# Three graph attention layers with linear attention mixing and routed experts

A Trainium2 kernel in raw Bass, and a series of changes to it. Each change is traced through the code, then its result is given.

For each of three layers the kernel walks 49 tiles of 128 destination nodes, and each tile walks its edge slots of 512 edges, held as four chunks of 128. SP loads batches of edge lists into `meta` and `dstb`, and the Pool queue gathers source rows of `table[l]` into a ring of four slots in `gat`. PE selects the destination terms into `uv_p`, the vector engine adds the gathered terms to form logits, ACT takes their exponentials, and PE sums the weighted messages in PSUM. Between the slot loops each tile runs side work in five parts: a linear attention over all nodes in layers 0 and 1, and the expert network in the last layer. Counting semaphores such as `slot_done`, `gathered`, `uv_ready`, `logit_ready` and `mix_free` order the engines.

## The inputs

The reference program's inputs, by name, type and shape:

~~~text
x: float32 [6250, 256]
src: int32 [200000]
dst: int32 [200000]
L0_gnn_W: float32 [3, 256, 256]
L0_gnn_al: float32 [3, 8, 32]
L0_gnn_ar: float32 [3, 8, 32]
L0_gnn_b: float32 [3, 256]
L0_mix_Wq: float32 [256, 256]
L0_mix_Wkv: float32 [512, 256]
L0_mix_Wproj: float32 [256, 256]
L0_mix_bproj: float32 [256]
L0_ffn_gamma: float32 [256]
L0_ffn_beta: float32 [256]
L0_ffn_Wr: float32 [256, 8]
L0_ffn_br: float32 [8]
L0_ffn_W1: float32 [8, 256, 512]
L0_ffn_b1: float32 [8, 512]
L0_ffn_W2: float32 [8, 512, 256]
L0_ffn_b2: float32 [8, 256]
~~~

## The kernel

This version passes the check below. Parts that the changes do not touch are left out, as marked.

~~~python
import numpy as np
import concourse.bass as bass
from concourse import mybir
from contextlib import ExitStack
F32 = mybir.dt.float32
BF16 = mybir.dt.bfloat16
I32 = mybir.dt.int32
U32 = mybir.dt.uint32
U16 = mybir.dt.uint16
ALU = mybir.AluOpType
ACT = mybir.ActivationFunctionType
AX = mybir.AxisListType
P = 128
N = 6250
E = 200000
C = 256
H = 8
D = C // H
LAYERS = 3
NT = -(-N // P)
NP = NT * P
CH = 4
SLOT = CH * P
RING = 4
LISTS = 2 * RING
BATCH = 4
LEAST = 5
CTL = 11
BLK = P + P // D
THIRD = 21846
CELL = 64
SHIFT = (SLOT // CELL).bit_length() - 1
CELLS = 32
EP = CELLS * CELL * P
NO_NODE = 65535
SLOTS_MAX = EP // SLOT + LISTS
TOTAL_MAX = NT * SLOTS_MAX
ROUNDS = TOTAL_MAX // P + 9
BIG = 4096
EXT = C + 3 * H
MSG = H * (D + 1)
ROW = MSG + 2 * H
UV = 2 * H
PARTS = 3
EXPERTS = 8
HID = 512
HB = HID // P
SLOPE = 0.2
LEAK = 0.01
EPS = 1e-5
R_LOGIT, R_MAX, R_INDEX, R_D, R_T, R_W12, R_W = 0, 8, 16, 24, 28, 32, 40
SAFE = 60.0
LOW = -1e30
K_ID, K_IOTA, K_BASE, K_VALID, K_CELL, K_CINV, K_TRI, K_LAST, K_MASK, K_ONE, K_NODE = (
# ... lines 55 to 57 left out
K_PREV = K_NODE + NT + 1
K_NEXT = K_PREV + NT
K_ALL = K_NEXT + NT
# ... lines 61 to 78 left out
def build(nc, a, out):
    es = ExitStack()
    with es:
        def sb(name, shape, dt=F32):
            return es.enter_context(nc.sbuf_tensor(name, shape, dt))
        def sem(name):
            return es.enter_context(nc.semaphore(name))
        table = [nc.dram_tensor(f"table{l}", (NP, ROW), F32).ap() for l in range(LAYERS)]
        xnT_d = nc.dram_tensor("xnT_d", (NT, P, C), F32).ap()
        qT_d = nc.dram_tensor("qT_d", (NT, P, C), F32).ap()
        ctl_d = nc.dram_tensor("ctl_d", (NT, CTL), I32).ap()
        row_lists = nc.dram_tensor("row_lists", (ROUNDS * P * SLOT * 2,), I32).ap()
        dst_lists = nc.dram_tensor("dst_lists", (ROUNDS * P * SLOT,), U16).ap()
        dst16_d = nc.dram_tensor("dst16_d", (EP,), U16).ap()
# ... lines 93 to 164 left out
        def by_head(x):
            return x.rearrange("p (h d) -> p h d", h=H)
        bank = [es.enter_context(nc.psum_tensor(f"bank{i}", [P, 512], F32)) for i in range(8)]
# ... lines 168 to 170 left out
        q_psum = bank[1][:, 0:C]
        tp = hp = bank[3]
        ex_p = bank[4][:, 0:CH * H].rearrange("p (c h) -> p c h", h=H)
        turned_p = (bank[6], bank[7]), (bank[0], bank[1])
        first_tp, first_hp = (tp, bank[2]), (bank[4], bank[5])
        bias_p = y_psum[1][:, C:2 * C]
        x_in, k_in, w_in, d_in, late_in, experts_in = map(sem, ("x_in", "k_in", "w_in", "d_in", "late_in", "experts_in"))
        ext_ready, var_ready, std_ready, flags_ready, flagsT_ready, slots_ready, sums_ready, ctl_ready = map(
            sem, ("ext_ready", "var_ready", "std_ready", "flags_ready", "flagsT_ready", "slots_ready", "sums_ready",
                  "ctl_ready"))
        turn_taken = sem("turn_taken")
        mask_ready, offset_ready, at_written, rows_in, rows_real, rows_turned, rows_whole, rows_kept, lists_kept = map(
            sem, ("mask_ready", "offset_ready", "at_written", "rows_in", "rows_real", "rows_turned", "rows_whole",
# ... lines 184 to 209 left out
        f_var, f_std = sem("f_var"), sem("f_std")
        f_xn, f_tp, f_xT, f_lg, f_d, f_t, f_w, f_wT_p, f_wT, f_h, f_g, f_y, f_yd, f_acc = map(
            sem, ("f_xn", "f_tp", "f_xT", "f_lg", "f_d", "f_t", "f_w", "f_wT_p", "f_wT", "f_h", "f_g",
                  "f_y", "f_yd", "f_acc"))
        f_out = sem("f_out")
        ROWS = [[16 * (NT // 2 + 2), 16 * (NT // 2 + 1)]] + [[16 * (NT + 1), 0]] * (LAYERS - 1)
        LATE = 6
        AHEAD = LISTS
        block = es.enter_context(nc.Block())
        def tile_slots(eng, T, columns=(3, 9)):
            row = ctl[0:1, bass.ds(T, 1), columns[0]:columns[1]].rearrange("a b c -> a (b c)")
            _, values = nc.values_load_multi_w_load_instructions(row, engines=[eng.engine], min_val=0, max_val=TOTAL_MAX)
            return values
        def tile_loads(eng, T):
            row = ctl[0:1, bass.ds(T, 1), 0:5].rearrange("a b c -> a (b c)")
            _, values = nc.values_load_multi_w_load_instructions(row, engines=[eng.engine], min_val=0, max_val=EP - SLOT)
            return values
        def ring_rounds(eng):
            return eng.value_load(ctl[0:1, 0:1, 10:11].rearrange("a b c -> a (b c)"), min_val=NT // LISTS, max_val=TOTAL_MAX // LISTS)
        def exact_asked(eng, l):
            eng.wait_ge(ctl_in, 16)
            eng.wait_ge(span_ready, l + 1)
            return eng.value_load(span_flag, min_val=0, max_val=1)
        @block.sync
        def _(sp):
            sp.dma_start(dcell, a["dst"].rearrange("(p a b) -> p a b", p=P, b=CELL)).then_inc(d_in, 16)
            sp.dma_start(kc[:], a["consts"]).then_inc(k_in, 16)
            for l in range(LAYERS):
                sp.dma_start(wext[:, l, :, 0:C], a["W"][l].rearrange("(k p) c -> p k c", p=P)).then_inc(w_in, 16)
            sp.dma_start(albc, a["al"].rearrange("(a l) c -> a l c", a=1).to_broadcast([P, LAYERS, C])).then_inc(w_in, 16)
            sp.dma_start(arbc, a["ar"].rearrange("(a l) c -> a l c", a=1).to_broadcast([P, LAYERS, C])).then_inc(w_in, 16)
            sp.dma_start(res[:], a["x"].rearrange("(t p) c -> p t c", p=P)).then_inc(x_in, 16)
            for dst, src in ((b_bc[:], a["b"].rearrange("(a l) c -> a l c", a=1).to_broadcast([P, LAYERS, C])),
                             (bproj[:], a["bproj"].rearrange("(a c) -> a c", a=1).to_broadcast([P, C])),
                             (br[:], a["br"].rearrange("(a c) -> a c", a=1).to_broadcast([P, EXPERTS])),
                             (wqT[:], a["wqT"].rearrange("(k p) c -> p k c", p=P)),
                             (wkvT[:], a["wkvT"].rearrange("(k p) c -> p k c", p=P)),
                             (wpT[:], a["wpT"].rearrange("(k p) c -> p k c", p=P))):
                sp.dma_start(dst, src).then_inc(late_in, 16)
            sp.wait_ge(d16_ready, 1)
            sp.dma_start(dst16_d.rearrange("(p e) -> p e", p=P), d16).then_inc(d16_out, 16)
            sp.wait_ge(ctl_ready, 1)
            sp.dma_start(ctl_d, ismall[0:NT, 16:16 + CTL]).then_inc(ctl_out, 16)
            sp.wait_ge(ctl_out, 16)
# ... lines 254 to 266 left out
            for l in range(LAYERS):
                def edges_of(g, start, first):
                    return nc.s_assert_within(start + (g - first) * SLOT, 0, EP - SLOT,
                                              skip_runtime_bounds_check_because="a tile's slots end inside the padding")
# ... lines 271 to 278 left out
                turned_lists = row_lists.rearrange("(r p k f) -> r p k f", p=P, k=P // BATCH, f=BATCH * CH * 2)
                def load_batch(b):
                    half = (b % 2) * BATCH
                    sp.dma_start(meta[:, bass.ds(half, BATCH), :, :].rearrange("p s c w -> p (s c w)"),
                                 turned_lists[bass.ds(b // (P // BATCH), 1), :, bass.ds(b % (P // BATCH), 1), :].rearrange("r p k f -> p (r k f)")
                                 ).then_inc(meta_in[l], 16)
                    sp.dma_start(dstb[:, bass.ds(half, BATCH), :].rearrange("p s e -> p (s e)"),
                                 dst_lists[bass.ds(b * (BATCH * SLOT), BATCH * SLOT)].rearrange("(a e) -> a e", a=1).to_broadcast([P, BATCH * SLOT])
                                 ).then_inc(meta_in[l], 16)
                if l == 0:
                    sp.wait_ge(lists_kept, 1)
                    rounds = ring_rounds(sp)
                sp.wait_ge(slot_done[l], BATCH - 1)
                load_batch(0)
                sp.wait_ge(meta_in[l], 32)
                sp.sem_inc(list_ready[l], BATCH - 1)
                if l == 0:
                    load_batch(1)
                    sp.wait_ge(meta_in[l], 64)
                    sp.sem_inc(list_ready[l], BATCH)
                    for dst, src in ((w1[:, :, :, :], a["W1"].rearrange("e (k p) h -> p e k h", p=P)),
                                     (w2[:, :, :, :], a["W2"].rearrange("e (k p) c -> p e k c", p=P)),
                                     (b1[:], a["b1"]), (b2[:], a["b2"]), (gb[:], a["gb"]),
                                     (wr[:], a["Wr"].rearrange("(k p) c -> p k c", p=P))):
                        sp.dma_start(dst, src).then_inc(experts_in, 16)
                with sp.Fori(2 if l == 0 else 1, LISTS // BATCH * rounds + 1) as b:
                    sp.wait_ge(slot_done[l], BATCH * b + (BATCH - 1))
                    sp.sem_inc(turn_taken, 1)
                    load_batch(b)
                    sp.wait_ge(meta_in[l], 32 * b + 32)
                    sp.sem_inc(list_ready[l], BATCH)
            sp.wait_ge(f_out, 16 * (NT + 2))
        @block.gpsimd
        def _(pool):
# ... lines 313 to 323 left out
            def keep_destinations(i, j):
                pool.dma_start(dst_lists[bass.ds((4 * i + j) * (P * SLOT), P * SLOT)].rearrange("(p w) -> p w", p=P), dstb[:, j, :]).then_inc(rows_kept, 16)
# ... lines 326 to 338 left out
                pool.wait_ge(rows_kept, pool.snap(128 * i + 128))
                pool.sem_inc(turn_taken, 1)
            pool.sem_inc(lists_kept, 1)
            for l in range(LAYERS):
                def gather_row(m, r, c, s_done):
                    pool.indirect_dma_start(gat[:, r, c, :], None, table[l],
                                            bass.IndirectOffsetOnAxis(meta[:, m, c, 0:1].bitcast(U32), 0)
                                            ).then_inc(s_done, 16)
                def announce(r, turn):
                    pool.wait_ge(slot_in[l][r], 16 * CH * turn)
                    pool.sem_inc(gathered[l], 1)
                for b in range(len(row_out[l])):
                    if ROWS[l][b]:
                        pool.wait_ge(row_out[l][b], ROWS[l][b])
                with pool.If(exact_asked(pool, l) > 0), pool.Fori(0, NT) as T:
                    shift, first, _, _, last, _ = tile_slots(pool, T)
                    with pool.Fori(first, last + 1) as g:
                        pool.wait_ge(seg_meta[l], 16 * (g + shift))
                        pool.sem_inc(turn_taken, 1)
                        for c in range(CH):
                            gather_row(0, 0, c, seg_rows[l])
                pool.wait_ge(list_ready[l], 1)
                pool.wait_ge(slot_done[l], AHEAD)
                for c in range(CH):
                    gather_row(1, 1, c, slot_in[l][1])
                with pool.Fori(0, rounds) as i:
                    for j in range(LISTS):
                        m, before, r = (j + 2) % LISTS, (j + 1) % RING, (j + 2) % RING
                        if m % BATCH == 0:
                            pool.wait_ge(list_ready[l], LISTS * i + j + 2)
                            pool.sem_inc(turn_taken, 1)
                        pool.wait_ge(slot_done[l], LISTS * i + (j + 2 + AHEAD - RING))
                        pool.sem_inc(turn_taken, 1)
                        for c in range(CH):
# ... lines 373 to 377 left out
        def _(act):
            def row_copy(T, b, l, turn, psum):
# ... lines 380 to 382 left out
                act.activation(hrow[:, b, MSG:ROW], psum[:, C:C + UV], ACT.Copy)
                act.activation(eler[:, bass.ds(T, 1), :].rearrange("p a c -> p (a c)"), psum[:, C:EXT], ACT.Copy).then_inc(hp_free[l], 1)
            for b in range(2):
                act.sem_inc(row_out[0][b], 16)
# ... lines 387 to 389 left out
            def deviations(T, count, turn):
                act.wait_ge(var_ready, turn)
                act.activation(rstd[:, bass.ds(T, count)], rstd[:, bass.ds(T, count)], ACT.Sqrt).then_inc(std_ready, 1)
            deviations(0, 3, 1)
            def first_copy(T, b, turn):
                act.wait_ge(xT_out[b], 16 * turn)
                act.wait_ge(xT_psum, T + 1)
                act.activation(xT[:, b, :, :].rearrange("p a b -> p (a b)"), first_tp[b][:, 0:C], ACT.Copy).then_inc(xT_ready, 1)
            first_copy(0, 0, 1)
            def first_pair(i):
                first_copy(2 * i + 1, 1, i + 1)
                row_copy(2 * i, 0, 0, i + 1, first_hp[0])
                first_copy(2 * i + 2, 0, i + 2)
                row_copy(2 * i + 1, 1, 0, i + 1, first_hp[1])
# ... lines 404 to 410 left out
            def deviation(T):
                act.wait_ge(f_var, T + 1)
                act.activation(deviate, deviate, ACT.Sqrt).then_inc(f_std, 1)
# ... lines 414 to 419 left out
            def to_features(T):
                act.wait_ge(f_tp, T + 1)
                for c in range(2):
                    act.activation(xT[:, 0, c, :], tp[:, c * P:(c + 1) * P], ACT.Identity,
                                   bias=gb[:, 2 + c:3 + c], scale=gb[:, c:c + 1]).then_inc(f_xT, 1)
            def router_tanh(T):
                act.wait_ge(f_d, T + 1)
                act.activation(rt[:, R_T:R_T + 1], rt[:, R_D:R_D + 1], ACT.Tanh, scale=0.5).then_inc(f_t, 1)
            def weights_copy(T):
                act.wait_ge(f_wT_p, T + 1)
                act.activation(wT, hp[0:EXPERTS, P:2 * P], ACT.Copy).then_inc(f_wT, 1)
            def store_tile(T):
                act.wait_ge(f_acc, T + 1)
# ... lines 433 to 435 left out
            for l in range(LAYERS):
# ... lines 437 to 442 left out
                def warm_exp():
                    act.drain()
                    act.activation(warm[:, 1:2], warm[:, 0:1], ACT.Exp)
                def weigh(n):
                    act.wait_ge(logit_ready[l], n)
                    act.activation(ex_p, lg[:], ACT.Exp).then_inc(ex_ready[l], 1)
                def turned(T):
                    act.wait_ge(xoT_psum[l], T + 1)
                    act.activation(xT[:, 0, :, :].rearrange("p a b -> p (a b)"), tp[:, 0:C], ACT.Copy).then_inc(xoT_ready[l], 1)
                def next_rows(T):
                    row_copy(T, 0, l + 1, T + 1, hp)
                    act.drain()
                    act.dma_start(table[l + 1][bass.ds(T * P, P), :], hrow[:, 0, :]).then_inc(row_out[l + 1][0], 16)
                def pairs(T, after):
                    shift, first, end1, end2, last, _ = tile_slots(act, T)
                    n0, n1, n2, n3 = (act.snap(v + shift) for v in (first, end1, end2, last))
                    weigh(n0)
                    after(0)
                    with act.Fori(n0 + 1, n1) as n:
                        weigh(n)
                    after(1)
                    with act.Fori(n1, n2) as n:
                        weigh(n)
                    after(2)
                    with act.Fori(n2, n3) as n:
                        weigh(n)
                    after(3)
                    weigh(n3)
                    after(4)
                def tile(T, previous):
                    def after(part):
                        if part == 1 and previous is not None:
                            turned(previous)
                        if part == 2:
                            if l == 0:
                                act.wait_ge(mix_psum, T + 1)
                                act.wait_ge(mix_free, T + 1)
                                act.activation(vx[:, 0:C], bank[5][:, C:2 * C], ACT.Copy)
                                act.activation(neg[:, 0:C], bank[5][:, 0:C], ACT.Relu, scale=-1.0)
                                act.activation(neg[:, C:2 * C], q_psum, ACT.Relu, scale=-1.0)
                            if previous is not None:
                                next_rows(previous)
                            if l == 0:
                                load_input((T + 1) % NT)
                                act.drain()
                                act.activation(epos, neg, ACT.Exp, scale=-1.0).then_inc(exp_ready, 1)
                            if l == 1:
                                act.wait_ge(at_psum, T + 1)
                                load_queries((T + 1) % NT)
                        if part == 3 and l == 1:
                            act.wait_ge(atT_psum, T + 1)
                            act.activation(ats, bank[7][:, 0:C], ACT.Copy).then_inc(ats_ready, 1)
                        if part == 4 and l == 0:
                            act.wait_ge(kq_ready, T + 1)
                            act.dma_start(qT_d[bass.ds(T, 1), :, :].rearrange("a p c -> (a p) c"), kq[:, C:2 * C]).then_inc(q_out, 16)
                    pairs(T, after)
                def experts(part, T, following, done, paired):
                    if part == 0 and T is not None:
                        gelu(T, 0)
                        gelu(T, 1)
                    if part == 1:
                        if done is not None:
                            store_tile(done)
                        if T is not None:
                            router_tanh(T)
                        if T is not None:
                            gelu(T, 2)
                            gelu(T, 3)
                        if following is not None:
                            deviation(following)
                    if part == 2 and T is not None:
                        gelu(T, 4)
                        gelu(T, 5)
                    if part == 3 and T is not None:
                        weights_copy(T)
                        gelu(T, 6)
                        gelu(T, 7)
                    if part == 4 and following is not None:
                        to_features(following)
                    if paired:
                        warm_exp()
                def last_tile(T, expert, following, done):
                    pairs(T, lambda part: experts(part, expert, following, done, True))
                def load_input(T):
                    act.dma_start(xnTs.rearrange("p b n -> p (b n)"),
                                  xnT_d[bass.ds(T, 1), :, :].rearrange("a p c -> (a p) c")).then_inc(xnT_in, 16)
                def load_queries(T):
                    act.dma_start(qTs.rearrange("p b n -> p (b n)"),
                                  qT_d[bass.ds(T, 1), :, :].rearrange("a p c -> (a p) c")).then_inc(qT_in, 16)
                if l == 0:
                    act.activation(warm[:, 0:1], zb[:, 0:1], ACT.Copy)
# ... lines 534 to 537 left out
                    load_queries(0)
                if l + 1 < LAYERS:
                    tile(0, None)
                    with act.Fori(1, NT) as T:
                        tile(T, T - 1)
                    turned(NT - 1)
                    next_rows(NT - 1)
                    act.wait_ge(xnT_in if l == 0 else qT_in, 16 * (NT + 1))
                else:
                    act.wait_ge(experts_in, 16 * LATE)
                    act.sem_inc(f_out, 16)
                    act.sem_inc(f_out, 16)
                    warm_exp()
                    last_tile(0, None, None, None)
                    last_tile(1, None, 0, None)
                    last_tile(2, 0, 1, None)
# ... lines 554 to 560 left out
                if l == 0:
                    act.wait_ge(q_out, 16 * (NT + 1))
        @block.vector
        def _(dve):
            dve_v = nc.vector
            def res_tile(T):
                return res[:, bass.ds(T, 1), :].rearrange("p a c -> p (a c)")
            dve.wait_ge(k_in, 16)
            dve.wait_ge(d_in, 16)
            lo, hi = small[:, 0:CELLS], small[:, 32:32 + CELLS]
            dve_v.tensor_reduce(lo, dcell, AX.X, ALU.min)
# ... lines 572 to 575 left out
            NC = NT * CELLS
# ... lines 577 to 667 left out
            dve_v.tensor_copy(out_ctl[:, 6:7], third[:, 1:2]).then_inc(ctl_ready, 1)
            dve.wait_ge(w_in, 16 * (LAYERS + 2))
            hv = hit[:, 0:LAYERS * 2 * C].rearrange("p (l k c) -> p l k c", l=LAYERS, k=2)
            hr = hit[:, 0:LAYERS * 2 * C].rearrange("p (l h d) -> p l h d", l=LAYERS * 2, h=H)
# ... lines 672 to 709 left out
            def real_rows(j):
                dve_v.tensor_copy(kept_rows[:, j, :], kept_rows[:, j, :].bitcast(I32)).then_inc(rows_real, 1)
# ... lines 712 to 785 left out
            def out_tile(T):
                return yacc[:, bass.ds(T % 2, 1), :].rearrange("p a c -> p (a c)")
            def gather_expert(T, e):
# ... lines 789 to 791 left out
                dve_v.scalar_tensor_tensor(out_tile(T), y_psum[e % 2][:, 0:C], rt[:, R_W + e:R_W + e + 1],
                                           res_tile(T) if e == 0 else out_tile(T), ALU.mult, ALU.add).then_inc(f_yd, 1)
                dve.drain()
            def finish_tile(T):
# ... lines 796 to 800 left out
            def experts(part, T, following):
                if part == 0 and T is not None:
                    largest_two(T)
                if part == 1 and T is not None:
                    weights(T)
                    gather_expert(T, 0)
                    gather_expert(T, 1)
                if part == 2:
                    if following is not None:
                        normalise(following)
                    if T is not None:
                        gather_expert(T, 2)
                        gather_expert(T, 3)
                if part == 3 and T is not None:
                    gather_expert(T, 4)
                    gather_expert(T, 5)
                if part == 4 and T is not None:
                    gather_expert(T, 6)
# ... lines 819 to 893 left out
                dve_v.tensor_tensor(rest, rest, part[1], ALU.subtract)
                dve.drain()
                dve_v.tensor_copy(part[2], rest).then_inc(uvb_ready, 1)
            dve_v.memset(uvb[:, NT, :, :], 0.0)
            for l in range(LAYERS):
                dve.wait_ge(hp_free[l], NT + (2 if l == 0 else 1))
                if l == 0:
                    dve.wait_ge(lists_kept, 1)
                reference_logits(l)
                dve.drain()
                dve.sem_inc(slot_done[l], AHEAD)
                dve.sem_inc(selT_ready[l], AHEAD)
                dve.sem_inc(agg_done[l], 1)
                dve.sem_inc(acc_free[l], 1)
# ... lines 908 to 910 left out
                if l == 0:
                    dve.wait_ge(late_in, 16 * LATE)
                    dve_v.tensor_tensor(b_bc[:, 2, :], b_bc[:, 2, :], bproj[:], ALU.add)
                def selectT(g, T, done):
                    dve.wait_ge(list_ready[l], g)
                    dve_v.tensor_scalar(selT[:], dstb[:, bass.ds(g % LISTS, 1), :].rearrange("p a e -> p (a e)"),
                                        node[:, bass.ds(T, 1)], None, ALU.is_equal).then_inc(done, 1)
                selectT(1, 0, selT_first)
                def rows_of(g):
                    return gat[:, bass.ds(g % RING, 1), :, :].rearrange("p a c w -> p (a c) w")
                def logits(T, g, n, g_next, T_next, opening=False):
                    dve.wait_ge(uv_ready[l], n)
                    dve_v.tensor_reduce(lg2[:], uv_p[:, 0:CH * PARTS * UV].rearrange("p (c k w) -> p c w k", k=PARTS, w=UV), AX.X, ALU.add)
                    dve.drain()
                    if opening:
                        dve_v.tensor_scalar(iota_t[:], iota, base[:, bass.ds(T, 1)], None, ALU.add)
                    dve.wait_ge(gathered[l], g)
                    dve_v.tensor_tensor(lg2[:], rows_of(g)[:, :, MSG:ROW], lg2[:], ALU.add)
                    dve.drain()
                    dve_v.tensor_tensor(lg[:], lg2[:, :, 0:H], lg2[:, :, H:UV], ALU.max).then_inc(logit_ready[l], 1)
                    selectT(g_next, T_next, selT_ready[l])
                def messages(g, n):
# ... lines 933 to 951 left out
                def activate(T):
# ... lines 953 to 957 left out
                    else:
# ... lines 959 to 964 left out
                        dve_v.tensor_scalar(deviate, bag[:, 0, 1:2], 1.0 + EPS, EPS * EPS, ALU.mult, ALU.add).then_inc(f_var, 1)
                def pairs(T, previous, after):
                    shift, first = tile_slots(dve, T, (3, 5))
                    n_first = dve.snap(first + shift)
                    logits(T, first, n_first, first + 1, T, True)
                    messages(first, n_first)
                    if l + 1 < LAYERS:
                        end1, end2, last, g_next, unshared = tile_slots(dve, T, (5, 10))
                    if previous is not None:
                        divide(previous, n_first)
                    select(first, n_first, tile_first[l])
                    if l + 1 == LAYERS:
                        end1, end2, last, g_next, unshared = tile_slots(dve, T, (5, 10))
                    if previous is not None:
                        if l + 1 < LAYERS:
                            activate(previous)
                        else:
                            dve.drain()
                        dve.sem_inc(turn_taken, 1)
                        with dve.Fori(unshared, first + 2):
                            dve.sem_inc(slot_done[l], 1)
                    else:
                        dve.drain()
                        dve.sem_inc(slot_done[l], 1)
                    after(0)
                    for part, (begin, end) in enumerate(((first + 1, end1), (end1, end2), (end2, last))):
                        with dve.Fori(begin, end) as g:
                            n = dve.snap(g + shift)
                            logits(T, g, n, g + 1, T)
                            messages(g, n)
                            select(g, n, slot_done[l])
                        after(1 + part)
                    n_last = dve.snap(last + shift)
                    logits(T, last, n_last, g_next, T + 1)
                    messages(last, n_last)
                    select(last, n_last, tile_last[l])
                    after(4)
# ... lines 1002 to 1009 left out
                                        den.unsqueeze(3).to_broadcast([P, 2, P // D, D]), ALU.mult).then_inc(at_ready, 1)
                def attended(T):
                    dve.wait_ge(o_psum, T + 1)
                    dve_v.tensor_tensor(res_tile(T), res_tile(T), bank[6][:, 0:C], ALU.add).then_inc(o_free, 1)
                def tile(T, previous):
                    def after(part):
                        if l == 0 and part == 3:
                            dve.wait_ge(mix_free, T + 1)
                            dve.wait_ge(q_out, 16 * (T + 1))
                            dve.wait_ge(exp_ready, T + 1)
                            dve_v.tensor_copy(vx[:, C:C + 1], valid[:, bass.ds(T, 1)])
                            dve_v.scalar_tensor_tensor(kq[:, 0:C], bank[5][:, 0:C], 0.0, epos[:, 0:C], ALU.max, ALU.add)
                            dve_v.scalar_tensor_tensor(kq[:, C:2 * C], q_psum, 0.0, epos[:, C:2 * C], ALU.max, ALU.add).then_inc(kq_ready, 1)
                        if l == 1 and part == 1 and previous is not None:
                            attended(previous)
                        if l == 1 and part == 2:
                            attend(T)
                    pairs(T, previous, after)
# ... lines 1028 to 1031 left out
                    shift, _, _, _, last, _ = tile_slots(dve, NT - 1)
                    divide(NT - 1, dve.snap(last + shift + 1))
                    activate(NT - 1)
                    if l == 1:
                        attended(NT - 1)
                else:
                    dve.wait_ge(experts_in, 16 * LATE)
                    dve.sem_inc(f_yd, 2)
                    def last_tile(T, expert, following, done):
                        def after(part):
                            if part == 0 and done is not None:
                                finish_tile(done)
                            experts(part, expert, following)
                            if part == 1 and following is not None:
                                activate(following)
                        pairs(T, following, after)
# ... lines 1048 to 1071 left out
        def _(pe):
            pe.wait_ge(k_in, 16)
            pe.wait_ge(flags_ready, 1)
            fl = small[:, 128:128 + 2 * NT].rearrange("p (w t) -> p w t", w=2)
            pe.matmul(tp[0:NT, 0:P], fl[:, 0, :], ident, start=True, stop=True)
            pe.matmul(tp[0:NT, P:2 * P], fl[:, 1, :], ident, start=True, stop=True).then_inc(flagsT_ready, 1)
            pe.wait_ge(ranges_ready, 1)
            pe.matmul(tp[0:NT, 258:259], kc[0:NT, K_PREV:K_PREV + NT], small[0:NT, 238:239], start=True, stop=True).then_inc(prev_ready, 1)
            pe.wait_ge(slots_ready, 1)
            held = small[0:NT, 239:242]
            pe.matmul(tp[0:NT, 260:263], kc[0:NT, K_TRI:K_TRI + NT], held, start=True, stop=True)
            pe.matmul(tp[0:NT, 263:266], ones[0:NT, 0:NT], held, start=True, stop=True)
            pe.matmul(tp[0:NT, 266:269], kc[0:NT, K_NEXT:K_NEXT + NT], held, start=True, stop=True).then_inc(sums_ready, 1)
            pe.wait_ge(ctl_ready, 1)
            pe.wait_ge(ext_ready, 1)
# ... lines 1087 to 1089 left out
            with pe.Fori(0, (ring_rounds(pe) + 65) // 64) as i:
                for j in range(4):
                    pe.wait_ge(mask_ready, pe.snap(4 * i + (j + 1)))
                    pe.matmul(tp[:, 272:274], sel[0:NT, 0, :], small[0:NT, 0:2], start=True, stop=True).then_inc(offset_ready, 1)
                for j in range(4):
                    pe.wait_ge(rows_real, pe.snap(4 * i + (j + 1)))
# ... lines 1096 to 1100 left out
            def project(T, l, b, hp, s_before=None):
                pe.wait_ge(hp_free[l], T + 1)
                for k in range(2):
                    last = pe.matmul(hp[:, 0:EXT], xT[:, b, k, :], wext[:, l, k, :], start=(k == 0), stop=(k == 1))
                    if k == 0 and s_before is not None:
                        last.then_inc(s_before, 1)
                last.then_inc(h_done[l], 1)
            def turn_tile(src, s_done, tp=tp):
                pe.transpose(tp[:, 0:P], src[:, 0:P], ident)
                pe.transpose(tp[:, P:2 * P], src[:, P:C], ident).then_inc(s_done, 1)
            def first(T, b):
                pe.wait_ge(xn_ready, T + 2)
# ... lines 1113 to 1121 left out
            project(NT - 1, 0, 0, first_hp[0])
            def zeros(dst, start, stop):
                return pe.matmul(dst, zb[:, 0:P], zb[:, 0:dst.shape[1]], start=start, stop=stop)
            def turn_next(T):
                pe.wait_ge(f_xn, T + 1)
                turn_tile(xn[:, 1, :], f_tp)
# ... lines 1128 to 1132 left out
            def turn_weights(T):
                pe.wait_ge(f_w, T + 1)
                pe.matmul(hp[0:EXPERTS, P:2 * P], rt[:, R_W:R_W + EXPERTS], ident, start=True, stop=True).then_inc(f_wT_p, 1)
            def up(e):
                for k in range(HB):
# ... lines 1138 to 1156 left out
            def experts(part, T, following):
                if part == 0 and T is not None:
                    up(2)
                    down(T, 1)
                    up(3)
                if part in (1, 2) and T is not None:
                    down(T, 2 * part)
                    up(2 * part + 2)
                    if part == 2:
                        turn_weights(T)
                    down(T, 2 * part + 1)
                    up(2 * part + 3)
                if part == 3 and T is not None:
                    down(T, 6)
                    down(T, 7)
                if part == 3 and following is not None:
                    if T is not None:
                        pe.wait_ge(f_wT, T + 1)
                    turn_next(following)
            for l in range(LAYERS):
                pe.wait_ge(extremes, l + 1)
                pe.matmul(tp[0:2 * H, 0:P], small[:, 0:2 * H], ident, start=True, stop=True).then_inc(extremesT, 1)
                pe.wait_ge(spread, l + 1)
                pe.matmul(tp[:, 0:2 * H], ones[0:2 * H, :], small[0:2 * H, 32:48], start=True, stop=True).then_inc(spread_done, 1)
                def prepare(T):
                    for c in range(CH):
                        last = pe.matmul(uv_p[:, c * PARTS * UV:(c + 1) * PARTS * UV], selT[:, c * P:(c + 1) * P],
                                         uvb[:, bass.ds(T, 1), :, :].rearrange("p a k w -> p (a k w)"), start=True, stop=True)
                    last.then_inc(uv_ready[l], 1)
                def prepare_next(m, T):
                    pe.wait_ge(selT_ready[l], m)
                    prepare(T)
                with pe.If(exact_asked(pe, l) > 0), pe.Fori(0, NT) as T:
                    pe.wait_ge(seg_max[l], T + 1)
# ... lines 1191 to 1194 left out
                if l == 0:
                    pe.wait_ge(late_in, 16 * LATE)
                    pe.sem_inc(mix_free, 1)
                    for b in range(2):
                        zeros(bank[6 + b][:, 0:C + 1], True, False)
                pe.wait_ge(selT_first, l + 1)
                prepare(0)
                def aggregate(m, opens=False, closes=False):
                    for c in range(CH):
                        last = pe.matmul(acc[:, 0:MSG], sel[:, c, :], msg[:, bass.ds(m % 2, 1), c, :].rearrange("p a m -> p (a m)"),
                                         start=opens and c == 0, stop=closes and c + 1 == CH)
                    last.then_inc(agg_done[l], 1)
                def pairs(T, after, opening=None):
                    shift, first = tile_slots(pe, T, (3, 5))
                    m0 = pe.snap(first + AHEAD)
                    n0 = pe.snap(m0 + shift)
                    if opening is not None:
                        begin_experts(opening)
                    prepare_next(n0, T)
                    m1, m2, m3 = (pe.snap(v + AHEAD) for v in tile_slots(pe, T, (5, 8)))
                    pe.wait_ge(acc_free[l], T + 1)
                    pe.wait_ge(tile_first[l], T + 1)
                    aggregate(n0, opens=True)
                    after(0)
                    for part, (begin, end) in enumerate(((m0 + 1, m1), (m1, m2), (m2, m3))):
                        with pe.Fori(begin, end) as m:
                            n = pe.snap(m + shift)
                            prepare_next(n, T)
                            pe.wait_ge(slot_done[l], m)
                            aggregate(n)
                        after(1 + part)
                    n3 = pe.snap(m3 + shift)
                    prepare_next(n3, T + 1)
                    pe.wait_ge(tile_last[l], T + 1)
                    aggregate(n3, closes=True)
                    after(4)
                def turn_last(T):
                    pe.wait_ge(xo_ready[l], T + 1)
                    pe.wait_ge(hp_free[l + 1], T + 1)
                    turn_tile(xn[:, 0, :], xoT_psum[l])
                def project_last(T):
                    pe.wait_ge(xoT_ready[l], T + 1)
                    project(T, l + 1, 0, hp)
                def tile(T, previous):
                    def after(part):
                        if part == 0 and previous is not None:
                            turn_last(previous)
                        if part == 1:
                            if previous is not None:
                                project_last(previous)
                            if l == 0:
                                pe.wait_ge(xnT_in, 16 * (T + 1))
                                for c in range(2):
                                    pe.matmul(bank[5][:, :], xnTs[:, c, :], wkvT[:, c, :], start=(c == 0), stop=(c == 1))
                                for o in range(2):
                                    for c in range(2):
                                        last = pe.matmul(q_psum[:, o * P:(o + 1) * P], wqT[:, c, o * P:(o + 1) * P],
                                                         xnTs[:, c, :], start=(c == 0), stop=(c == 1))
                                last.then_inc(mix_psum, 1)
                            else:
                                pe.wait_ge(ctx_ready, 1)
                                pe.wait_ge(qT_in, 16 * (T + 1))
                                for b in range(2):
                                    last = pe.matmul(bank[5][:, b * BLK:(b + 1) * BLK], qTs[:, b, :], ctxk[:, b, :], start=True, stop=True)
                                last.then_inc(at_psum, 1)
                        if part == 4 and l == 0:
                            pe.wait_ge(kq_ready, T + 1)
                            for b in range(2):
                                last = pe.matmul(bank[6 + b][:, 0:C + 1], kq[:, b * P:(b + 1) * P], vx, start=False, stop=False)
                            last.then_inc(mix_free, 1)
                        if part == 3 and l == 1:
                            pe.wait_ge(at_ready, T + 1)
                            turn_tile(att, atT_psum, bank[7])
                        if part == 4 and l == 1:
                            pe.wait_ge(ats_ready, T + 1)
                            pe.wait_ge(o_free, T + 1)
                            for b in range(2):
                                last = pe.matmul(bank[6][:, 0:C], ats[:, b * P:(b + 1) * P], wpT[:, b, :], start=(b == 0), stop=(b == 1))
                            last.then_inc(o_psum, 1)
                    pairs(T, after)
                if l + 1 < LAYERS:
                    tile(0, None)
                    with pe.Fori(1, NT) as T:
                        tile(T, T - 1)
                    turn_last(NT - 1)
                    project_last(NT - 1)
                else:
                    pe.wait_ge(experts_in, 16 * LATE)
                    def last_tile(T, expert, following):
                        pairs(T, lambda part: experts(part, expert, following), expert)
                    last_tile(0, None, None)
                    last_tile(1, None, 0)
                    last_tile(2, 0, 1)
                    with pe.Fori(3, NT) as T:
# ... lines 1289 to 1295 left out
                if l == 0:
                    zeros(bank[6][:, 0:C + 1], False, True)
                    zeros(bank[7][:, 0:C + 1], False, True).then_inc(ctx_done, 1)
def kernel(**inputs):
    import concourse.bacc as bacc
# ... lines 1301 to 1318 left out
    for name, array in named.items():
        arrays[f"in_{name}"] = np.ascontiguousarray(array)
        aps[name] = nc.dram_tensor(f"in_{name}", array.shape, mybir.dt.from_np(array.dtype), kind="ExternalInput").ap()
    out = nc.dram_tensor("out_x", (NP, C), F32, kind="ExternalOutput").ap()
# ... lines 1323 to 1327 left out
~~~

## The check

Each version is built for the chip and then run in the instruction-level simulator with its race detector on. The run must end, and the outputs must be finite and agree with the reference within bounds. A version can fail by a data race (a PSUM bank conflict among them), a semaphore race, a deadlock, NaN or inf, wrong values, a read of memory that it has not written, or a refusal by the build. The simulator fills memory that was never written with NaN and refuses most reads of bytes that still belong to an earlier tile.

## Change 1, to the kernel above

~~~diff
--- before.py
+++ after.py
@@ -920,7 +920,14 @@
                     return gat[:, bass.ds(g % RING, 1), :, :].rearrange("p a c w -> p (a c) w")
                 def logits(T, g, n, g_next, T_next, opening=False):
                     dve.wait_ge(uv_ready[l], n)
-                    dve_v.tensor_reduce(lg2[:], uv_p[:, 0:CH * PARTS * UV].rearrange("p (c k w) -> p c w k", k=PARTS, w=UV), AX.X, ALU.add)
+                    if l + 1 < LAYERS:
+                        uv_e = uv_p[:, 0:CH * UV].rearrange("p (c w) -> p c w", w=UV)
+                    else:
+                        uv_e = lg2[:]
+                        dve_v.tensor_reduce(uv_e, uv_p[:, 0:CH * PARTS * UV].rearrange("p (c k w) -> p c w k", k=PARTS, w=UV), AX.X, ALU.add)
+                        dve.drain()
+                    dve.wait_ge(gathered[l], g)
+                    dve_v.tensor_tensor(lg2[:], rows_of(g)[:, :, MSG:ROW], uv_e, ALU.add)
                     dve.drain()
                     if opening:
                         dve_v.tensor_scalar(iota_t[:], iota, base[:, bass.ds(T, 1)], None, ALU.add)
~~~

In all but the last layer `logits` takes its PSUM term from the first `CH * UV` columns of `uv_p` instead of reducing over `PARTS`, and a wait on `gathered` and an add of the gathered rows are placed ahead of the existing ones. Two things are to be checked: whether those columns hold each chunk's complete sum as `prepare` writes it, and whether `lg2` receives `rows_of(g)[:, :, MSG:ROW]` exactly once.

`prepare` gives chunk `c` the columns `c * PARTS * UV:(c + 1) * PARTS * UV`. With `UV` 16 and `PARTS` 3 that is 48 columns a chunk: chunk 0 has 0 to 47, chunk 1 has 48 to 95. Each matmul is `start=True, stop=True` and leaves the three parts side by side, so no sum over parts exists in PSUM. `uv_e` reads columns 0 to 63 as four groups of 16. Chunk 0's three parts therefore become the terms of chunks 0, 1 and 2, and chunk 1's first part becomes that of chunk 3. In layers 0 and 1 no chunk receives its complete sum.

The new add writes `rows_of(g)[:, :, MSG:ROW]` plus `uv_e` to `lg2`. Below the `opening` block, `dve_v.tensor_tensor(lg2[:], rows_of(g)[:, :, MSG:ROW], lg2[:], ALU.add)` still stands, so the rows enter twice, in layer 2 as well. This second fault acts after the first, whose columns the earlier add consumes. The doubled term differs from edge to edge, so normalising the exponentials does not cancel it, and the outputs are wrong.

Verdict: it gives wrong values.

Result: the version gave wrong values.

~~~text
output 0 (6250, 256): relative error 2.415e-02 (under 2e-2 is asked for); farthest at (1442, 230): 1.5097973346710205 for 0.03757104277610779
~~~

## Change 2, to the kernel above

~~~diff
--- before.py
+++ after.py
@@ -342,8 +342,8 @@
             for l in range(LAYERS):
                 def gather_row(m, r, c, s_done):
                     pool.indirect_dma_start(gat[:, r, c, :], None, table[l],
-                                            bass.IndirectOffsetOnAxis(meta[:, m, c, 0:1].bitcast(U32), 0)
-                                            ).then_inc(s_done, 16)
+                                            bass.IndirectOffsetOnAxis(meta[:, m, c, 0:1].bitcast(U32), 0),
+                                            bounds_check=NP - 1, oob_is_err=False).then_inc(s_done, 16)
                 def announce(r, turn):
                     pool.wait_ge(slot_in[l][r], 16 * CH * turn)
                     pool.sem_inc(gathered[l], 1)
~~~

The indirect gathers in `gather_row` now carry a bounds check of `NP - 1` on the row index, with out-of-range indices not treated as errors. Two things are to be checked: whether every index that `meta` holds, padding included, lies within that bound so that each row of `gat` is written, and whether each gather still adds the 16 to `s_done` that `announce` and the other waits count.

`table[l]` is declared `(NP, ROW)`. `NT` is 49 and `NP` is 6272, so `NP - 1` = 6271 is its last row, while node ids stop at `N` - 1 = 6249. The index `meta[:, m, c, 0:1]` is on axis 0 and counts rows. `load_batch` copies `meta` from `row_lists`, and the diff touches no writer of either. The kernel above is stated to pass while gathering through these entries with no `bounds_check` given; an entry past 6271, padding included, would there lie beyond every row that the stores to `table[l]` fill. So all entries lie in 0 to 6271, the limit drops no fetch, and each gather writes all its rows of `gat`.

`.then_inc(s_done, 16)` is still attached to each gather. Four gathers, one for each `c` of `CH`, add 64 a slot, and `announce` waits for `16 * CH * turn`, which is 64 a turn. The DMA page of the Trainium skill states that all 16 engines post their +1 on this path whatever the shape. The counts therefore still mean landed rows when `gathered` rises.

Verdict: it passes the check.

Result: the version passed the check.

## Change 3, to the kernel above

~~~diff
--- before.py
+++ after.py
@@ -469,32 +469,33 @@
                     after(3)
                     weigh(n3)
                     after(4)
+                def store_queries(T):
+                    act.wait_ge(kq_ready, T + 1)
+                    act.dma_start(qT_d[bass.ds(T, 1), :, :].rearrange("a p c -> (a p) c"), kq[:, C:2 * C]).then_inc(q_out, 16)
                 def tile(T, previous):
                     def after(part):
                         if part == 1 and previous is not None:
                             turned(previous)
+                            if l == 0:
+                                store_queries(previous)
+                        if part == 3 and l == 0:
+                            act.wait_ge(mix_psum, T + 1)
+                            act.wait_ge(mix_free, T + 1)
+                            act.activation(vx[:, 0:C], bank[5][:, C:2 * C], ACT.Copy)
+                            act.activation(neg[:, 0:C], bank[5][:, 0:C], ACT.Relu, scale=-1.0)
+                            act.activation(neg[:, C:2 * C], q_psum, ACT.Relu, scale=-1.0)
+                            load_input((T + 1) % NT)
+                            act.drain()
+                            act.activation(epos, neg, ACT.Exp, scale=-1.0).then_inc(exp_ready, 1)
                         if part == 2:
-                            if l == 0:
-                                act.wait_ge(mix_psum, T + 1)
-                                act.wait_ge(mix_free, T + 1)
-                                act.activation(vx[:, 0:C], bank[5][:, C:2 * C], ACT.Copy)
-                                act.activation(neg[:, 0:C], bank[5][:, 0:C], ACT.Relu, scale=-1.0)
-                                act.activation(neg[:, C:2 * C], q_psum, ACT.Relu, scale=-1.0)
                             if previous is not None:
                                 next_rows(previous)
-                            if l == 0:
-                                load_input((T + 1) % NT)
-                                act.drain()
-                                act.activation(epos, neg, ACT.Exp, scale=-1.0).then_inc(exp_ready, 1)
                             if l == 1:
                                 act.wait_ge(at_psum, T + 1)
                                 load_queries((T + 1) % NT)
                         if part == 3 and l == 1:
                             act.wait_ge(atT_psum, T + 1)
                             act.activation(ats, bank[7][:, 0:C], ACT.Copy).then_inc(ats_ready, 1)
-                        if part == 4 and l == 0:
-                            act.wait_ge(kq_ready, T + 1)
-                            act.dma_start(qT_d[bass.ds(T, 1), :, :].rearrange("a p c -> (a p) c"), kq[:, C:2 * C]).then_inc(q_out, 16)
                     pairs(T, after)
                 def experts(part, T, following, done, paired):
                     if part == 0 and T is not None:
@@ -541,6 +542,8 @@
                     with act.Fori(1, NT) as T:
                         tile(T, T - 1)
                     turned(NT - 1)
+                    if l == 0:
+                        store_queries(NT - 1)
                     next_rows(NT - 1)
                     act.wait_ge(xnT_in if l == 0 else qT_in, 16 * (NT + 1))
                 else:
@@ -1013,7 +1016,7 @@
                     dve_v.tensor_tensor(res_tile(T), res_tile(T), bank[6][:, 0:C], ALU.add).then_inc(o_free, 1)
                 def tile(T, previous):
                     def after(part):
-                        if l == 0 and part == 3:
+                        if l == 0 and part == 4:
                             dve.wait_ge(mix_free, T + 1)
                             dve.wait_ge(q_out, 16 * (T + 1))
                             dve.wait_ge(exp_ready, T + 1)
@@ -1232,6 +1235,11 @@
                     pe.wait_ge(xo_ready[l], T + 1)
                     pe.wait_ge(hp_free[l + 1], T + 1)
                     turn_tile(xn[:, 0, :], xoT_psum[l])
+                def add_context(T):
+                    pe.wait_ge(kq_ready, T + 1)
+                    for b in range(2):
+                        last = pe.matmul(bank[6 + b][:, 0:C + 1], kq[:, b * P:(b + 1) * P], vx, start=False, stop=False)
+                    last.then_inc(mix_free, 1)
                 def project_last(T):
                     pe.wait_ge(xoT_ready[l], T + 1)
                     project(T, l + 1, 0, hp)
@@ -1239,6 +1247,12 @@
                     def after(part):
                         if part == 0 and previous is not None:
                             turn_last(previous)
+                            if l == 0:
+                                add_context(previous)
+                        if part == 2 and l == 0:
+                            for c in range(2):
+                                last = pe.matmul(bank[5][:, :], xnTs[:, c, :], wkvT[:, c, :], start=(c == 0), stop=(c == 1))
+                            last.then_inc(mix_psum, 1)
                         if part == 1:
                             if previous is not None:
                                 project_last(previous)
@@ -1257,11 +1271,6 @@
                                 for b in range(2):
                                     last = pe.matmul(bank[5][:, b * BLK:(b + 1) * BLK], qTs[:, b, :], ctxk[:, b, :], start=True, stop=True)
                                 last.then_inc(at_psum, 1)
-                        if part == 4 and l == 0:
-                            pe.wait_ge(kq_ready, T + 1)
-                            for b in range(2):
-                                last = pe.matmul(bank[6 + b][:, 0:C + 1], kq[:, b * P:(b + 1) * P], vx, start=False, stop=False)
-                            last.then_inc(mix_free, 1)
                         if part == 3 and l == 1:
                             pe.wait_ge(at_ready, T + 1)
                             turn_tile(att, atT_psum, bank[7])
@@ -1277,6 +1286,8 @@
                     with pe.Fori(1, NT) as T:
                         tile(T, T - 1)
                     turn_last(NT - 1)
+                    if l == 0:
+                        add_context(NT - 1)
                     project_last(NT - 1)
                 else:
                     pe.wait_ge(experts_in, 16 * LATE)
~~~

In layer 0 the feature-map work moves to later parts of the tile, the query store and context matmuls move into the next tile, and a `bank[5]` product is added in part 2. Two things are to be checked: whether `mix_psum` at `T + 1` means all tile `T` matmuls into `bank[5]` are complete, and whether `kq` and `vx` stay unchanged until `add_context` and `store_queries` have read them.

In layer 0 each tile now increments `mix_psum` twice on PE: with the last `q_psum` matmul of part 1 and with the second `bank[5]` matmul of part 2. ACT's part 3 still waits `act.wait_ge(mix_psum, T + 1)`. The count is 2T as tile T opens, so tile 0 passes on its part 1 increment and every later tile on older ones. `mix_free` at T + 1 comes from `add_context`, back in part 0, or for tile 0 from the `sem_inc` before the tiles. That leaves `weigh(n)`, which needs `logits` n and so `uv_ready` n, raised by `prepare_next` one slot earlier. Where the third loop has one trip, as when `LEAST` = 5 slots split evenly, that `prepare_next` precedes part 2's matmuls. ACT's `Copy` of `bank[5][:, C:2 * C]` is then unordered against PE's write of bank 5, a collision by the Trainium skill's PSUM page. `load_input` overwriting `xnTs` under those matmuls is a second fault, queued behind that read.

`kq` and `vx` hold: their rewriters wait for the `mix_free` of `add_context`, and `kq`'s also for `q_out`.

Verdict: it fails with a data race.

Result: the version failed with a data race.

~~~text
PsumBankConflict: PSUM bank conflict (core 0): Activation READ(bank5) and the earlier PE WRITE(bank5) both use PSUM bank 5, partitions 0-31, and nothing orders them: the earlier instruction is PE instruction #3510 and engine Activation is only synchronized with PE instructions through #3504. Two engines may not access one 2048-byte PSUM bank within the same 32-partition quadrant at the same time, reads included and whether or not their bytes overlap (here partitions 0-127 on PE and 0-127 on Activation): the bank is one single-ported RAM per partition and the hardware does not arbitrate. On trn2 the NEFF runs to completion and NRT reports TRAINIUM_NC_ERROR_TYPE_PSUM_COLLISION (NRT_EXEC_COMPLETED_WITH_ERR, code 1004), a colliding read can return corrupted data and a colliding Activation or DVE write is mostly dropped; measured for every pairing of a PE write, an Activation read or write and a DVE read or write in one block, clean across quadrants and across banks. Order the two with a semaphore wait, or put them on different banks. (neuron-cc's scheduler fences such pairs, in a pass concourse does not run; Tile serializes the accesses to each PSUM bank.)
[cut]
~~~

## Change 4, to the kernel above

~~~diff
--- before.py
+++ after.py
@@ -1180,8 +1180,13 @@
                 pe.matmul(tp[:, 0:2 * H], ones[0:2 * H, :], small[0:2 * H, 32:48], start=True, stop=True).then_inc(spread_done, 1)
                 def prepare(T):
                     for c in range(CH):
-                        last = pe.matmul(uv_p[:, c * PARTS * UV:(c + 1) * PARTS * UV], selT[:, c * P:(c + 1) * P],
-                                         uvb[:, bass.ds(T, 1), :, :].rearrange("p a k w -> p (a k w)"), start=True, stop=True)
+                        if l + 1 < LAYERS:
+                            for k in range(PARTS):
+                                last = pe.matmul(uv_p[:, c * UV:(c + 1) * UV], selT[:, c * P:(c + 1) * P],
+                                                 uvb[:, bass.ds(T, 1), k, :].rearrange("p a w -> p (a w)"), start=(k == 0), stop=(k + 1 == PARTS))
+                        else:
+                            last = pe.matmul(uv_p[:, c * PARTS * UV:(c + 1) * PARTS * UV], selT[:, c * P:(c + 1) * P],
+                                             uvb[:, bass.ds(T, 1), :, :].rearrange("p a k w -> p (a k w)"), start=True, stop=True)
                     last.then_inc(uv_ready[l], 1)
                 def prepare_next(m, T):
                     pe.wait_ge(selT_ready[l], m)
~~~

In all but the last layer `prepare` accumulates the `PARTS` products of each chunk in PSUM, into `UV` columns of `uv_p` per chunk, instead of writing them side by side. Two things are to be checked: whether each chunk's `start` matmul leaves the finished sums of the other chunks in that bank intact, and whether the columns and layout that `logits` reduces are those that `prepare` writes.

In layers 0 and 1 chunk `c` runs three matmuls into `uv_p[:, c * UV:(c + 1) * UV]`, with `start` at `k == 0` and `stop` at the last. The loop over `k` is the inner one, so a chunk's group closes before the next chunk's opens. The PSUM page of the Trainium skill says that a starting matmul clears the bank's written bits and leaves the data, and that matmuls complete in program order. No later matmul of the slot adds to a closed chunk, so the sums of chunks 0 to 3 stand intact in columns 0 to 63.

`logits` still reduces `uv_p[:, 0:CH * PARTS * UV]` as `"p (c k w) -> p c w k"`: 192 columns, 48 for each chunk. Its chunk 0 adds columns 0 to 47, which are the sums of chunks 0, 1 and 2 together. Its chunk 1 adds columns 48 to 95: chunk 3's sum and 32 columns that `prepare` does not write in these layers. Its chunks 2 and 3 take columns 96 to 191, which hold none of this slot's sums. In two layers the logits get wrong destination terms, and the outputs are wrong.

Verdict: it gives wrong values.

Result: the version gave wrong values.

~~~text
output 0 (6250, 256): relative error 4.378e-02 (under 2e-2 is asked for); farthest at (6186, 221): 1.0387600660324097 for 2.8770604133605957
~~~
